# Causal multi-head attention followed by a product-key expert layer

A Trainium2 kernel in raw Bass, and a series of changes to it. Each change is traced through the code, then its result is given.

Each queue except the sync queue, which only loads and stores, runs `iteration(b, late, older, nxt)`, a software pipeline in which four consecutive batches are at different stages: `nxt` is projected and normalised, `b` is attended, `late` has its experts selected, and `older` has its expert outputs weighted and summed. The scalar queue writes two slots of `sims`, the vector queue takes the top keys and pairs from them, and the GpSimd queue builds candidates and gathers between those steps. For the expert weights the vector queue writes `onehot` and `whot`, the tensor queue multiplies them chunk by chunk into the two PSUM banks `G[0]` and `G[1]`, and `apply_weights` multiplies each chunk into `hid`. `Signal` objects turn a batch number and a count into a semaphore threshold, so that waits such as `g_free.value(b, chunk - 1)` order the queues. The first and last iterations pass `None` for batches that do not exist.

## The inputs

The reference program's inputs, by name, type and shape:

~~~text
L0_attn_x: float32 [16, 512, 128]
L0_attn_w_qkv: float32 [384, 128]
L0_attn_w_proj: float32 [128, 128]
L0_attn_q_norm_w: float32 [8]
L0_attn_k_norm_w: float32 [8]
L0_ffn_w_q: float32 [2048, 128]
L0_ffn_keys: float32 [8, 32, 2, 128]
L0_ffn_expert_down: float32 [1024, 128]
L0_ffn_expert_up: float32 [1024, 128]
L0_ffn_norm_w: float32 [128]
~~~

## The kernel

This version passes the check below. Parts that the changes do not touch are left out, as marked.

~~~python
import concourse.bass as bass
from concourse import mybir
from contextlib import ExitStack
from itertools import islice
class Signal:
    def __init__(self, sem, per_batch, seed=0):
        self.sem, self.per_batch, self.seed = sem, per_batch, seed
    def value(self, b, n):
        assert self.seed + n >= 1 or (isinstance(b, int) and b * self.per_batch + self.seed + n >= 1)
        return b * self.per_batch + (self.seed + n)
def attention_then_peer_layer(nc, x, w_qkv, w_proj, q_norm_w, k_norm_w, w_q, keys, expert_down, expert_up,
                              norm_w, rope_table, out):
    fp32, bf16, fp16, u16, i32 = (
        mybir.dt.float32, mybir.dt.bfloat16, mybir.dt.float16, mybir.dt.uint16, mybir.dt.int32)
    ALU, ACT, AX = mybir.AluOpType, mybir.ActivationFunctionType, mybir.AxisListType
    P = 128
    BATCH, T, D = x.shape
    NT = T // P
    NH, HD = 16, 8
    NPAIR = NH // 2
    SLOTS = 8
    SCALE = float(HD) ** -0.5
    H, NK, TOPK = keys.shape[0], keys.shape[1], 8
    NEXP = expert_down.shape[0]
    NHI = NEXP // P
    NCAND = 20
    SAFE_SCORE = 0.0
    LN_EPS, RMS_EPS = 1e-5, 1e-6
    NEG = -1e30
    KC_AT = [0, 512, 1024, 896]
    PCOLS = 1280
    UNITS = 5 * 2
    NG = NH // 4
    ctx = ExitStack()
    with ctx:
        def sb(name, shape, dt):
            return ctx.enter_context(nc.sbuf_tensor(name, shape, dt))
        def pb(name):
            return ctx.enter_context(nc.psum_tensor(name, [P, 512], fp32))
        def sem(name):
            return ctx.enter_context(nc.semaphore(name))
        ident = sb("ident", [P, P], fp32)
        ident_b = sb("ident_b", [P, P], bf16)
        causal = sb("causal", [P, P], bf16)
        cand_no = sb("cand_no", [P, NCAND, TOPK], u16)
        wqkvT = sb("wqkvT", [P, 3 * D], fp32)
        wprojT = sb("wprojT", [P, D], fp32)
        simW = sb("simW", [P, 2, H, NK], fp32)
        downT = sb("downT", [P, NEXP], fp32)
        up = sb("up", [P, NHI, D], fp32)
        normw = sb("normw", [P, 1], fp32)
        far = sb("far", [P, 1], i32)
# ... lines 53 to 117 left out
        S = [pb("S0"), pb("S1")]
        OV = pb("OV")
        A = pb("A")
        F = [pb("F0"), pb("F1")]
        G = [pb("G0"), pb("G1")]
# ... lines 123 to 127 left out
        ROOT_STEPS = 11
# ... lines 129 to 148 left out
        kT_done = signal("kT_done", NT)
        s_ready = signal("s_ready", NG * UNITS)
        exp_done = signal("exp_done", NG * UNITS, 2)
        pv_done = signal("pv_done", NG, 1)
        oT_done = signal("oT_done", NG, 1)
# ... lines 154 to 170 left out
        hid_done = signal("hid_done", NHI, 2)
        dec = signal("dec", 4, 4)
        hot_done = signal("hot_done", 3)
        g_ready = signal("g_ready", 8)
# ... lines 175 to 180 left out
        out_ready = signal("out_ready", 1)
        seeded = [out_stored, sims_done, hid_done, kept, rest_done, stack_done, exp_done, pv_done, oT_done, ln1, dec, ln2, cand_done, top1_done, g_free]
        peak_ready = signal("peak_ready", NT * NH)
        peak_done = signal("peak_done", NT * NH)
# ... lines 185 to 188 left out
        A_USES = [(f"o{g}", [(o_done, g + 1)]) for g in range(NG)]
        A_USES += [("oTn", [(oTn_done, 1)]), ("proj", [(ln1, 1)])]
        C_USES = [("xT", [(xT_done, 1)])]
# ... lines 192 to 194 left out
        F_USES = [("xn", [(xn_done, 1)])]
        F_USES += [(f"sims{t}", [(sims_done, t + 1)]) for t in range(NT)]
        F_USES += [("sel", [(dec, 2)])]
        F_USES += [(f"hid{c}", [(hid_done, c + 1)]) for c in range(NHI)]
        def pass_wait(eng):
            eng.sem_inc(waits_passed, 1)
        def number(uses, use):
            return [name for name, _ in uses].index(use)
        def wait_read(eng, b, uses, i):
            for s, n in uses[i][1]:
                eng.wait_ge(s.sem, s.value(b, n - s.per_batch if i < 0 else n))
        def a_filled(b, use):
            return a_ready.value(b, number(A_USES, use) + 1)
        def wait_a_empty(eng, b, use):
            wait_read(eng, b, A_USES, number(A_USES, use) - 1)
        def bank_c(use):
            return S[number(C_USES, use) % 2]
        def c_filled(b, use):
            return c_ready.value(b, number(C_USES, use) + 1)
        def wait_c_empty(eng, b, use):
            i = number(C_USES, use) - 2
            if i < 0:
                eng.wait_ge(exp_done.sem, exp_done.value(b, 0))
            else:
                wait_read(eng, b, C_USES, i)
        def bank_f(use):
            return F[number(F_USES, use) % 2]
        def f_filled(b, use):
            return f_ready.value(b, number(F_USES, use) + 1)
        def wait_f_empty(eng, b, use):
            wait_read(eng, b, F_USES, number(F_USES, use) - 2)
        SCORES = [[(0, 0, 0)], [(0, 1, 0), (0, 3, 384)], [(0, 2, 0), (1, 2, 256)],
                  [(1, 0, 0)], [(1, 1, 0), (1, 3, 384)]]
        SIMS_UNIT = 4
        WEIGHT_STEPS = list(range(1, 9)) + list(range(13, 29))
        block = ctx.enter_context(nc.Block())
        @block.sync
        def _(sp):
            loads = [
                (wq_raw, w_q.rearrange("(g p) d -> p g d", p=P)),
                (keys_raw, keys.rearrange("(c h) k s d -> (h k) c s d", c=2)),
                (wqkv_raw, w_qkv.rearrange("(g p) d -> p g d", p=P)),
                (wproj_raw, w_proj),
                (down_raw, expert_down.rearrange("(g p) d -> p g d", p=P)),
                (up[:, :, :], expert_up.rearrange("(g p) d -> p g d", p=P)),
                (normw[:, :], norm_w.rearrange("(p a) -> p a", a=1)),
                (qkw[:, 0, :], q_norm_w.rearrange("(a n) -> a n", a=1).to_broadcast([P, HD])),
                (qkw[:, 1, :], k_norm_w.rearrange("(a n) -> a n", a=1).to_broadcast([P, HD])),
                (rope[:, :, :, :], rope_table.rearrange("(t p) c d -> p t c d", p=P)),
            ]
            for dst, src in loads:
                sp.dma_start(dst, src).then_inc(w_loaded, 16)
            def load_xa(b):
                sp.dma_start(xa[:, :, :], x[b].rearrange("(t p) d -> p t d", p=P)).then_inc(xa_loaded.sem, 16)
            def load_xr(b):
                sp.dma_start(xr[:, :, :], x[b].rearrange("(t p) d -> p t d", p=P)).then_inc(xr_loaded.sem, 16)
            def store(b):
                sp.wait_ge(out_ready.sem, out_ready.value(b, 1))
                sp.dma_start(out[b].rearrange("(t p) d -> p t d", p=P), r2[:, :, :]).then_inc(out_stored.sem, 16)
            def next_xa(b):
                sp.wait_ge(c_ready.sem, c_filled(b, "xT"))
                load_xa(b + 1)
            def next_xr(b):
                sp.wait_ge(ln1.sem, ln1.value(b, ln1.per_batch))
                load_xr(b + 1)
            load_xa(0)
            load_xr(0)
            for b in range(2):
                next_xa(b)
                next_xr(b)
            with sp.Fori(2, BATCH - 1) as b:
                next_xa(b)
                store(b - 2)
                next_xr(b)
            for b in range(BATCH - 3, BATCH):
                store(b)
            sp.wait_ge(out_stored.sem, out_stored.value(BATCH - 1, 16))
# ... lines 272 to 337 left out
            def iteration(b, late, older, nxt):
                if late is not None:
                    candidates(late, 0)
                    candidates(late, 1)
                    gather(late, 0)
                    candidates(late, 2)
                    gather(late, 1)
                    candidates(late, 3)
                    gather(late, 2)
                    gather(late, 3)
                if nxt is not None:
                    for half in range(2):
                        rotate(nxt, half)
                        split(nxt, half)
                if late is not None:
                    keep_rows(late)
# ... lines 354 to 362 left out
        def _(act):
            act.wait_ge(w_loaded, 160)
            def normed(b):
                act.wait_ge(f_ready.sem, f_filled(b, "xn"))
                bank = bank_f("xn")
                act.activation(xn[:, :], bank[:, :], ACT.Copy, scale=normw[:, 0:1]).then_inc(xn_done.sem, 1)
            def similarities(b, t):
                act.wait_ge(f_ready.sem, f_filled(b, f"sims{t}"))
                act.wait_ge(top1_done.sem, top1_done.value(b, t - 1))
                bank = bank_f(f"sims{t}")
                act.activation(sims[:, t % 2].rearrange("p s h k -> p (s h k)"), bank[:, :], ACT.Copy)\
                    .then_inc(sims_done.sem, 1)
# ... lines 375 to 401 left out
            def transposed(b, t):
                act.wait_ge(c_ready.sem, c_filled(b, f"Q{t}"))
                act.activation(qT[:, :, t * P:(t + 1) * P], stacked(bank_c(f"Q{t}")), ACT.Copy)\
                    .then_inc(qT_done.sem, 1)
                act.wait_ge(c_ready.sem, c_filled(b, f"K{t}"))
                src = stacked(bank_c(f"K{t}"))
                act.activation(kT[0][0:64, :, t * P:(t + 1) * P], src[0:64], ACT.Copy)
                act.activation(kT[1][64:128, :, t * P:(t + 1) * P], src[64:128], ACT.Copy).then_inc(kT_done.sem, 1)
            def exps(b, g, units):
                act.wait_ge(pv_done.sem, pv_done.value(b, g))
                for u in units:
                    n = g * UNITS + u
                    act.wait_ge(s_ready.sem, s_ready.value(b, n + 1))
                    h = 2 * (u // 5)
                    src = S[n % 2][:, :]
                    if u % 5 == 2:
                        dst = prob[:, h:h + 2, KC_AT[2]:KC_AT[2] + 256]
                        src = src.rearrange("p (h n) -> p h n", h=2)
                    else:
                        h, at = (h + u % 5 // 3, 0 if u % 5 in (0, 3) else 512)
                        dst = prob[:, h, at:at + 512]
                    act.activation(dst, src, ACT.Exp, scale=SCALE).then_inc(exp_done.sem, 1)
            def attended(b, g):
                act.wait_ge(pv_done.sem, pv_done.value(b, g + 1))
                if g:
                    act.wait_ge(a_ready.sem, a_filled(b, f"o{g - 1}"))
                act.activation(oT, OV[:, :], ACT.Copy).then_inc(oT_done.sem, 1)
            def iteration(b, late, older, nxt):
                for g in range(NG):
                    if b is not None:
                        exps(b, g, range(SIMS_UNIT))
                    if late is not None and g < 2:
                        similarities(late, 2 + g)
                    if b is not None:
                        exps(b, g, range(SIMS_UNIT, UNITS))
                        attended(b, g)
                if nxt is not None:
                    act.wait_ge(c_ready.sem, c_filled(nxt, "xT"))
                    act.activation(xT[:, :], bank_c("xT")[:, :], ACT.Copy).then_inc(xT_done.sem, 1)
                    taken_qkv(nxt, 0)
                    taken_qkv(nxt, 1)
                if b is not None:
                    act.wait_ge(a_ready.sem, a_filled(b, "oTn"))
                    act.activation(oTn, A[:, :], ACT.Copy).then_inc(oTn_done.sem, 1)
                if nxt is not None:
                    first_parts(nxt, 0)
                if late is not None:
                    hidden(late, 0)
                    hidden(late, 1)
                if nxt is not None:
                    second_parts(nxt, 0)
                    taken_qkv(nxt, 2)
                    taken_qkv(nxt, 3)
                if late is not None:
                    for c in range(2, NHI):
                        hidden(late, c)
                if nxt is not None:
                    transposed(nxt, 0)
                    transposed(nxt, 1)
                if b is not None:
                    normed(b)
                if nxt is not None:
                    first_parts(nxt, 1)
                if b is not None:
                    similarities(b, 0)
                if nxt is not None:
                    second_parts(nxt, 1)
                if b is not None:
                    similarities(b, 1)
                if nxt is not None:
                    transposed(nxt, 2)
                    transposed(nxt, 3)
            iteration(None, None, None, 0)
            iteration(0, None, None, 1)
            iteration(1, 0, None, 2)
            with act.Fori(2, BATCH - 1) as b:
                iteration(b, b - 1, b - 2, b + 1)
            iteration(BATCH - 1, BATCH - 2, BATCH - 3, None)
            iteration(None, BATCH - 1, BATCH - 2, None)
            iteration(None, None, BATCH - 1, None)
        @block.tensor
        def _(pe):
            pe.wait_ge(w_loaded, 160)
            pe.wait_ge(const_done, 4)
            raw = ([wqkv_raw[:, g, :] for g in range(3)] + [wproj_raw] + [down_raw[:, g, :] for g in range(8)]
                   + [keys_raw[:, c, s, :] for s in range(2) for c in range(2)])
            for bank, quad in zip((S[0], S[1], OV, A), range(4)):
                for i in range(4):
                    last = nc.tensor.transpose(bank[:, i * P:(i + 1) * P], raw[4 * quad + i], ident[:, :])
                last.then_inc(set_tr, 1)
            pe.wait_ge(set_ev, 4)
            for s in range(2):
                for h in range(H):
                    col = (s * H + h) * NK
                    last = nc.tensor.matmul(G[0][:, col:col + NK], wq_raw[:, 2 * h + s, :],
# ... lines 497 to 513 left out
            def transpose_stack(b, t):
                pe.wait_ge(stack_done.sem, stack_done.value(b, t // 2 + 1))
                for side, use in enumerate("QK"):
                    wait_c_empty(pe, b, f"{use}{t}")
                    st = stack[:, side, t % 2].rearrange("p (j h) s d -> p j (h s d)", h=2)
                    for j in range(NPAIR):
                        last = nc.tensor.transpose(stacked(bank_c(f"{use}{t}"))[:, j, :], st[:, j, :], ident_b[:, :])
                    last.then_inc(c_ready.sem, 1)
            def shift_by_maxima(b):
                pe.wait_ge(kT_done.sem, kT_done.value(b, NT))
                wait_a_empty(pe, b, "o0")
                for t in range(NT):
                    keys_up_to = (t + 1) * P
                    for h in range(NH):
                        n = t * NH + h
                        if n:
                            pe.wait_ge(peak_done.sem, peak_done.value(b, n))
                        nc.tensor.matmul(A[:, 0:keys_up_to], qT[:, h // 2, t * P:keys_up_to],
                                         kT[h % 2][:, h // 2, 0:keys_up_to], start=True, stop=False,
                                         skip_group_check=True)
                        nc.tensor.matmul(A[:, t * P:keys_up_to], causal[:, :], ident_b[:, :], start=False,
                                         stop=True, skip_group_check=True).then_inc(peak_ready.sem, 1)
                pe.wait_ge(peak_done.sem, peak_done.value(b, NT * NH))
                for t in range(NT):
                    pe.wait_ge(shift_steps.sem, shift_steps.value(b, 1 + 4 * (t + 1)))
                    if t:
                        pe.wait_ge(shift_added.sem, shift_added.value(b, t))
                    st = shift.rearrange("p (j h) c d -> p j (h c d)", h=2)
                    for j in range(NPAIR):
                        last = nc.tensor.transpose(stacked(A)[:, j, :], st[:, j, :], ident_b[:, :])
                    last.then_inc(shift_turned.sem, 1)
                pe.wait_ge(shift_added.sem, shift_added.value(b, NT))
            def scores(b, g, units):
                if g == 0:
                    pe.wait_ge(kT_done.sem, kT_done.value(b, NT))
                for u in units:
                    n = g * UNITS + u
                    pe.wait_ge(exp_done.sem, exp_done.value(b, n - 1))
                    j = 2 * g + u // 5
# ... lines 553 to 560 left out
            def attend(b, g):
                pe.wait_ge(exp_done.sem, exp_done.value(b, (g + 1) * UNITS))
                pe.wait_ge(oT_done.sem, oT_done.value(b, g))
                if g == 0:
                    pe.wait_ge(ln2.sem, ln2.value(b, 1 - 3 * ln2.per_batch))
                for kc in range(NT):
                    for i in range(4):
                        last = nc.tensor.matmul(
                            OV[32 * i:32 * i + HD + 1, kc * P:T], vp[:, kc, 4 * g + i, :],
                            prob[:, i, KC_AT[kc]:KC_AT[kc] + T - kc * P], start=(kc == 0), stop=(kc == NT - 1),
                            skip_group_check=True)
                last.then_inc(pv_done.sem, 1)
            def transpose_o(b, g):
                pe.wait_ge(oT_done.sem, oT_done.value(b, g + 1))
                wait_a_empty(pe, b, f"o{g}")
                for t in range(NT):
                    last = nc.tensor.transpose(A[:, t * P:(t + 1) * P], oT[:, t * P:(t + 1) * P], ident[:, :])
                last.then_inc(a_ready.sem, 1)
# ... lines 579 to 592 left out
            def project_similarities(b, t):
                bank = bank_f(f"sims{t}")
                wait_f_empty(pe, b, f"sims{t}")
                pe.wait_ge(xn_done.sem, xn_done.value(b, 1))
                nc.tensor.matmul(bank[:, :], xn[:, t * P:(t + 1) * P],
                                 simW[:, :, :, :].rearrange("p s h k -> p (s h k)"), start=True, stop=True)\
                    .then_inc(f_ready.sem, 1)
# ... lines 600 to 612 left out
            def transpose_selection(b):
# ... lines 614 to 622 left out
                last.then_inc(f_ready.sem, 1)
            def weights(b, part):
                chunk, quarter = part // 4, part % 4
                pair, bank = chunk // 4, G[chunk % 2]
                if part % 16 == 0:
                    pe.wait_ge(hot_done.sem, hot_done.value(b, 2 + pair))
                if quarter == 0:
                    pe.wait_ge(g_free.sem, g_free.value(b, chunk - 1))
                for i in range(8 * quarter, 8 * quarter + 8):
                    t = chunk % 4 * 32 + i
                    for w_part in range(3):
                        last = nc.tensor.matmul(bank[:, 16 * i:16 * i + 16], onehot[:, :, pair, t],
                                                whot[:, w_part, :, :, t],
                                                start=(w_part == 0), stop=(w_part == 2))
                if quarter == 3:
                    last.then_inc(g_ready.sem, 1)
            def expert_outputs(b):
                pe.wait_ge(g_free.sem, g_free.value(b, 8))
                batches = min(3, BATCH - b) if isinstance(b, int) else 3
                pe.wait_ge(oT_done.sem, oT_done.value(b, NG * batches))
                for t in range(NT):
                    for c in range(NHI):
                        last = nc.tensor.matmul(OV[:, t * P:(t + 1) * P], hid[:, c, t * P:(t + 1) * P],
                                                up[:, c, :], start=(c == 0), stop=(c == NHI - 1))
                last.then_inc(ffn_ready.sem, 1)
            def iteration(b, late, older, nxt):
                for step in range(NG * UNITS):
                    g, u = step // UNITS, step % UNITS
                    if b is not None:
                        scores(b, g, [u])
                        if u == 1 and g:
                            attend(b, g - 1)
                    if older is not None and step in WEIGHT_STEPS:
                        weights(older, 8 + WEIGHT_STEPS.index(step))
                    if b is not None and u == UNITS - 1 and g:
                        transpose_o(b, g - 1)
                    if late is not None and u == SIMS_UNIT and g < 2:
                        project_similarities(late, 2 + g)
                if late is not None:
                    transpose_selection(late)
                if b is not None:
                    attend(b, NG - 1)
                if nxt is not None:
                    transpose_x(nxt)
                if b is not None:
                    transpose_o(b, NG - 1)
                if nxt is not None:
                    project_qkv(nxt, 0)
                    project_qkv(nxt, 1)
                if b is not None:
                    turn_outputs(b)
                    project_out(b)
                if nxt is not None:
                    project_qkv(nxt, 2)
                    project_qkv(nxt, 3)
                if older is not None:
                    expert_outputs(older)
                if late is not None:
                    hidden_products(late)
                if nxt is not None:
                    transpose_stack(nxt, 0)
                    transpose_stack(nxt, 1)
                if b is not None:
                    transpose_yi(b)
                    project_similarities(b, 0)
                    project_similarities(b, 1)
                if nxt is not None:
                    transpose_stack(nxt, 2)
                if late is not None:
                    for part in range(0, 4):
                        weights(late, part)
                if nxt is not None:
                    transpose_stack(nxt, 3)
                if late is not None:
                    for part in range(4, 8):
                        weights(late, part)
                if nxt is not None:
                    with pe.If(far_scores != 0):
                        shift_by_maxima(nxt)
            iteration(None, None, None, 0)
            iteration(0, None, None, 1)
            iteration(1, 0, None, 2)
            with pe.Fori(2, BATCH - 1) as b:
                iteration(b, b - 1, b - 2, b + 1)
            iteration(BATCH - 1, BATCH - 2, BATCH - 3, None)
            iteration(None, BATCH - 1, BATCH - 2, None)
            iteration(None, None, BATCH - 1, None)
        @block.vector
        def _(dve):
            for s in seeded:
                dve.sem_inc(s.sem, s.seed)
            spare = (SLOTS - 2) * HD
            rows = stack[:, :, :, :, :, :].rearrange("p s t h c d -> p s (t h) (c d)")
            dve.memset(rows[:, 0, :, spare:], 0.0)
            dve.memset(rows[:, 1, :, spare + 3:], 0.0)
            dve.memset(rows[:, 1, :, spare:spare + 3], 1.0)
            dve.memset(kT[0][64:128, :, :], 0.0)
            dve.memset(kT[1][0:64, :, :], 0.0)
            dve.memset(whot[:, :, :, :, :], 0.0)
            dve.memset(vp[:, :, :, HD:HD + 1], 1.0)
            dve.wait_ge(w_loaded, 160)
            for tab, k in ((cosw, 0), (sinw, 1)):
# ... lines 725 to 737 left out
            dve.wait_ge(bound_steps, 4)
            dve.tensor_scalar(far[:, :], most_sq, (SAFE_SCORE / (SCALE * HD)) ** 2, None, ALU.is_gt)\
                .then_inc(bound_steps, 1)
            dve.wait_ge(bound_steps, 5)
# ... lines 742 to 750 left out
            def inverse_root(x, y, t, steps, b, n, beside=()):
                los = iter(beside)
                def step(instruction):
                    instruction.then_inc(steps.sem, 1)
                    for lo in islice(los, 1):
                        one_hot(lo)
                yb = y.bitcast(i32)
                step(dve.tensor_scalar(yb, x.bitcast(i32), 1, None, ALU.logical_shift_right))
                dve.wait_ge(steps.sem, steps.value(b, n + 1))
                step(dve.tensor_scalar(yb, yb, -1.0, float(0x5F3759DF), ALU.mult, ALU.add))
                for k in range(n + 2, n + ROOT_STEPS, 3):
                    dve.wait_ge(steps.sem, steps.value(b, k))
                    step(dve.tensor_tensor(t, x, y, ALU.mult))
                    dve.wait_ge(steps.sem, steps.value(b, k + 1))
                    step(dve.scalar_tensor_tensor(t, t, -0.5, y, ALU.mult, ALU.mult))
                    dve.wait_ge(steps.sem, steps.value(b, k + 2))
                    step(dve.scalar_tensor_tensor(y, t, 1.5, y, ALU.add, ALU.mult))
                dve.wait_ge(steps.sem, steps.value(b, n + ROOT_STEPS))
            def normalise(b, half, older=None, beside=()):
                n = half * (1 + ROOT_STEPS)
                groups = lambda a: a[:, :, :, :, :].rearrange("p s t h d -> p (s t h) d")
                dve.wait_ge(sq_done.sem, sq_done.value(b, 2 * half + 2))
                dve.tensor_reduce(qk_ms[:, 0:64], groups(qk_a), AX.X, ALU.add).then_inc(ms_done.sem, 1)
                dve.wait_ge(ms_done.sem, ms_done.value(b, half + 1))
                dve.tensor_scalar(qk_ms[:, 0:64], qk_ms[:, 0:64], HD * RMS_EPS, None, ALU.add)\
                    .then_inc(qroot.sem, 1)
                dve.wait_ge(qroot.sem, qroot.value(b, n + 1))
                cols = 64
                if older is not None:
                    dve.wait_ge(ln2.sem, ln2.value(older, 4))
                    cols = 64 + NT
                inverse_root(qk_ms[:, 0:cols], qk_rs[:, 0:cols], qk_t[:, 0:cols], qroot, b, n + 1, beside)
                dve.tensor_tensor(groups(qk_n), groups(qk_n), qk_rs[:, 0:64].unsqueeze(2).to_broadcast([P, 64, HD]),
                                  ALU.mult).then_inc(qn_done.sem, 1)
            def shift_by_maxima(b):
# ... lines 786 to 793 left out
                for t in range(NT):
                    dve.wait_ge(shift_steps.sem, shift_steps.value(b, 1 + 4 * t))
                    if t:
                        dve.wait_ge(shift_turned.sem, shift_turned.value(b, t))
                    first, second, third = (shift[:, :, SLOTS - 2, i] for i in range(3))
                    dve.tensor_scalar(first, peak[:, t, :], -1.0, None, ALU.mult).then_inc(shift_steps.sem, 1)
                    dve.wait_ge(shift_steps.sem, shift_steps.value(b, 2 + 4 * t))
                    dve.scalar_tensor_tensor(peak_rest[:, t, :], peak[:, t, :], -1.0, first, ALU.mult,
                                             ALU.subtract).then_inc(shift_steps.sem, 1)
                    dve.wait_ge(shift_steps.sem, shift_steps.value(b, 3 + 4 * t))
# ... lines 804 to 809 left out
                    dve.tensor_tensor(qt, qt, stacked(A), ALU.add).then_inc(shift_added.sem, 1)
            def normalise_o(b, g):
                if g == 0:
                    dve.wait_ge(out_stored.sem, out_stored.value(b, -32))
                dve.wait_ge(a_ready.sem, a_filled(b, f"o{g}"))
                heads = A[:, :].rearrange("p (t h c) -> p t h c", t=NT, h=4)
                dve.reciprocal(rden[:, :, :], heads[:, :, :, HD]).then_inc(rden_done.sem, 1)
                dve.wait_ge(rden_done.sem, rden_done.value(b, g + 1))
                dve.tensor_tensor(o[:, :, 4 * g:4 * g + 4, :], heads[:, :, :, 0:HD],
                                  rden[:, :, :].unsqueeze(3).to_broadcast([P, NT, 4, HD]), ALU.mult)\
                    .then_inc(o_done.sem, 1)
# ... lines 821 to 846 left out
            def norm1_rows(b):
                dve.wait_ge(kept.sem, kept.value(b, 0))
                for t in range(NT):
                    last = dve.tensor_scalar(y_new[:, t, :], r1[:, t, :], mv[0][:, t, 0:1], rs[:, 0, t:t + 1],
                                             ALU.subtract, ALU.mult)
                last.then_inc(ln1.sem, 1)
            def norm2(b):
# ... lines 854 to 859 left out
                dve.tensor_scalar(qk_ms[:, 64:64 + NT], mv[1][:, :, 1], LN_EPS, None, ALU.add)\
                    .then_inc(ln2.sem, 1)
            def norm2_root(b):
                dve.wait_ge(ln2.sem, ln2.value(b, 4))
                inverse_root(qk_ms[:, 64:64 + NT], qk_rs[:, 64:64 + NT], qk_t[:, 64:64 + NT], root_alone,
                             b - (BATCH - 3), 0)
            def norm2_rows(b):
                for t in range(NT):
                    last = dve.tensor_scalar(r2[:, t, :], r2[:, t, :], mv[1][:, t, 0:1],
                                             qk_rs[:, 64 + t:65 + t], ALU.subtract, ALU.mult)
                last.then_inc(out_ready.sem, 1)
            def top_keys(b, t):
                dve.wait_ge(sims_done.sem, sims_done.value(b, t + 1))
                pass_wait(dve)
                for s in range(2):
                    for h in range(H):
                        last = dve.max(out=topv[:, t, s, h, :], in_=sims[:, t % 2, s, h, :])
                last.then_inc(topv_done.sem, 1)
                dve.wait_ge(topv_done.sem, topv_done.value(b, t + 1))
                pass_wait(dve)
                for s in range(2):
                    for h in range(H):
                        last = dve.max_index(topi[:, t, s, h, :], topv[:, t, s, h, :], sims[:, t % 2, s, h, :])
                last.then_inc(top1_done.sem, 1)
            def top_pairs(b, t):
                dve.wait_ge(cand_done.sem, cand_done.value(b, t + 1))
                pass_wait(dve)
                for h in range(H):
                    last = dve.max(out=fsel[:, t, h, :], in_=candv[:, t % 2, h, :])
                last.then_inc(fsel_done.sem, 1)
                dve.wait_ge(fsel_done.sem, fsel_done.value(b, t + 1))
                pass_wait(dve)
                for h in range(H):
                    last = dve.max_index(psel[:, t % 2, h, :], fsel[:, t, h, :], candv[:, t % 2, h, :])
                last.then_inc(top2_done.sem, 1)
                dve.wait_ge(top2_done.sem, top2_done.value(b, t + 1))
                dims = [P, H, NCAND, TOPK]
                dve.tensor_tensor(gat[:, t % 2], psel[:, t % 2].unsqueeze(2).to_broadcast(dims),
                                  cand_no[:, :, :].unsqueeze(1).to_broadcast(dims), ALU.is_equal)\
                    .then_inc(hotc_done.sem, 1)
            def selected(b, t):
                dve.wait_ge(gat_done.sem, gat_done.value(b, 2 * t + 2))
                dve.tensor_reduce(esel[:, t, :].rearrange("p (h k) -> p h k", h=H),
                                  gat[:, t % 2, :, 0:10, :].rearrange("p h c k -> p h k c"), AX.X, ALU.add).then_inc(esel_done.sem, 1)
            def decode(b):
                bank = bank_f("sel")
                flat = lambda a: a.rearrange("p a t -> p (a t)")
                e, w = bank[:, 0:2 * P], bank[:, 2 * P:4 * P]
                w0, w1, w2 = (flat(wpart[:, i]) for i in range(3))
                dve.wait_ge(f_ready.sem, f_filled(b, "sel"))
                dve.tensor_copy(flat(eint[:, :, :]), e)
                dve.tensor_scalar(w0, w, 0.0, None, ALU.max).then_inc(dec.sem, 1)
                dve.wait_ge(dec.sem, dec.value(b, 1))
                dve.tensor_scalar(flat(elo[:, :, :]), flat(eint[:, :, :]), P - 1, None, ALU.bitwise_and)
                dve.tensor_scalar(flat(ehi[:, :, :]), flat(eint[:, :, :]), NEXP - P, None, ALU.bitwise_and)
                dve.scalar_tensor_tensor(flat(wrest[:, :, :]), w, 0.0, w0, ALU.max, ALU.subtract)\
                    .then_inc(dec.sem, 1)
                dve.wait_ge(dec.sem, dec.value(b, 2))
                dve.tensor_copy(w1, flat(wrest[:, :, :])).then_inc(dec.sem, 1)
                dve.wait_ge(dec.sem, dec.value(b, 3))
                dve.tensor_tensor(w2, flat(wrest[:, :, :]), w1, ALU.subtract).then_inc(dec.sem, 1)
            def one_hot(lo):
                dve.tensor_scalar(onehot[:, lo, :, :], elo[:, :, :], float(lo), None, ALU.is_equal)
            def one_hots(los):
                for lo in los:
                    one_hot(lo)
            def hi_one_hots(b):
                for hi in range(NHI):
                    last = dve.tensor_scalar(hot_hi[:, hi, :], ehi[:, :, :].rearrange("p a t -> p (a t)"),
                                             float(hi * P), None, ALU.is_equal)
                last.then_inc(hot_done.sem, 1)
            def weighted_one_hots(b, pair):
                dve.wait_ge(dec.sem, dec.value(b, 4))
                dve.wait_ge(hot_done.sem, hot_done.value(b, 1))
                if pair == 1:
                    dve.wait_ge(g_ready.sem, g_ready.value(b, 4))
                for part in range(3):
                    for i in range(2):
                        rows = slice(64 * i, 64 * i + 64)
                        w = wpart[rows, part, pair, :].unsqueeze(1).to_broadcast([64, NHI, P])
                        last = dve.tensor_tensor(whot[rows, part, i], hot_hi[rows, :, pair * P:pair * P + P], w,
                                                 ALU.mult)
                last.then_inc(hot_done.sem, 1)
            def apply_weights(b, chunk):
                if chunk == 0:
                    dve.wait_ge(hid_done.sem, hid_done.value(b, NHI))
                dve.wait_ge(g_ready.sem, g_ready.value(b, chunk + 1))
                pair, t0 = chunk // 4, chunk % 4 * 32
                h = hid[:, :, :].rearrange("p c (a s t) -> p a s c t", a=2, s=2)[:, pair, :, :, t0:t0 + 32]
                g = G[chunk % 2][:, :].rearrange("p (t s c) -> p s c t", s=2, c=NHI)
                dve.tensor_tensor(h, g, h, ALU.mult).then_inc(g_free.sem, 1)
            def iteration(b, late, older, nxt):
                if older is not None:
                    apply_weights(older, 2)
                if late is not None:
                    top_pairs(late, 0)
                    top_keys(late, 2)
                if older is not None:
                    apply_weights(older, 3)
                    weighted_one_hots(older, 1)
                if late is not None:
                    top_pairs(late, 1)
                    selected(late, 0)
                    top_keys(late, 3)
                if b is not None:
                    normalise_o(b, 0)
                if older is not None:
                    apply_weights(older, 4)
                if late is not None:
                    top_pairs(late, 2)
                    selected(late, 1)
                if older is not None:
                    apply_weights(older, 5)
                if late is not None:
                    top_pairs(late, 3)
                    selected(late, 2)
                if b is not None:
                    normalise_o(b, 1)
                if older is not None:
                    apply_weights(older, 6)
                if late is not None:
                    selected(late, 3)
                if older is not None:
                    apply_weights(older, 7)
                if late is not None:
                    decode(late)
                if b is not None:
                    normalise_o(b, 2)
                hot = (lambda first, last: range(first, last)) if late is not None else (lambda first, last: ())
                one_hots(hot(0, 20))
                if b is not None:
                    normalise_o(b, 3)
                one_hots(hot(20, 30))
                if nxt is not None:
                    normalise(nxt, 0, beside=hot(30, 40))
                else:
                    one_hots(hot(30, 40))
                if b is not None:
                    norm1(b, beside=hot(40, 50))
                else:
                    one_hots(hot(40, 50))
                one_hots(hot(50, 76))
                if older is not None:
                    norm2(older)
                if nxt is not None:
                    normalise(nxt, 1, older, beside=hot(76, 86))
                else:
                    one_hots(hot(76, 86))
                    if older is not None:
                        norm2_root(older)
                if older is not None:
                    norm2_rows(older)
                one_hots(hot(86, P))
                if late is not None:
                    hi_one_hots(late)
                    weighted_one_hots(late, 0)
                if b is not None:
                    top_keys(b, 0)
                if late is not None:
                    apply_weights(late, 0)
                if b is not None:
                    norm1_rows(b)
                    top_keys(b, 1)
                if late is not None:
                    apply_weights(late, 1)
                if nxt is not None:
                    with dve.If(far_scores != 0):
                        shift_by_maxima(nxt)
            iteration(None, None, None, 0)
            iteration(0, None, None, 1)
            iteration(1, 0, None, 2)
            with dve.Fori(2, BATCH - 1) as b:
                iteration(b, b - 1, b - 2, b + 1)
            iteration(BATCH - 1, BATCH - 2, BATCH - 3, None)
            iteration(None, BATCH - 1, BATCH - 2, None)
            iteration(None, None, BATCH - 1, None)
_INS = ["L0_attn_x", "L0_attn_w_qkv", "L0_attn_w_proj", "L0_attn_q_norm_w", "L0_attn_k_norm_w", "L0_ffn_w_q",
        "L0_ffn_keys", "L0_ffn_expert_down", "L0_ffn_expert_up", "L0_ffn_norm_w"]
def rope_constants(seq_len, head_dim, theta):
    import numpy as np
    freqs = theta ** (-np.arange(0, head_dim, 2, dtype=np.float32) / head_dim)
    ang = np.arange(seq_len, dtype=np.float32)[:, None] * freqs.astype(np.float32)[None, :]
    return np.stack([np.cos(ang), np.sin(ang)], axis=1).astype(np.float32)
def kernel(**inputs):
    import numpy as np
    import concourse.bacc as bacc
    from concourse import mybir
    from concourse.bass_utils import run_bass_kernel_spmd
    nc = bacc.Bacc("TRN2", target_bir_lowering=False, num_devices=1)
    arrays = {f"in_{n}": np.ascontiguousarray(inputs[n]) for n in _INS}
    arrays["in_rope"] = rope_constants(inputs["L0_attn_x"].shape[1], inputs["L0_attn_q_norm_w"].shape[0], 32.0)
    args = [nc.dram_tensor(n, a.shape, mybir.dt.from_np(a.dtype), kind="ExternalInput").ap()
            for n, a in arrays.items()]
    out = nc.dram_tensor("out", inputs["L0_attn_x"].shape, mybir.dt.float32, kind="ExternalOutput").ap()
# ... lines 1054 to 1056 left out
~~~

## The check

Each version is built for the chip and then run in the instruction-level simulator with its race detector on. The run must end, and the outputs must be finite and agree with the reference within bounds. A version can fail by a data race (a PSUM bank conflict among them), a semaphore race, a deadlock, NaN or inf, wrong values, a read of memory that it has not written, or a refusal by the build. The simulator fills memory that was never written with NaN and refuses most reads of bytes that still belong to an earlier tile.

## Change 1, to the kernel above

~~~diff
--- before.py
+++ after.py
@@ -24,7 +24,7 @@
     NEXP = expert_down.shape[0]
     NHI = NEXP // P
     NCAND = 20
-    SAFE_SCORE = 0.0
+    SAFE_SCORE = 64.0
     LN_EPS, RMS_EPS = 1e-5, 1e-6
     NEG = -1e30
     KC_AT = [0, 512, 1024, 896]
@@ -226,7 +226,7 @@
         SCORES = [[(0, 0, 0)], [(0, 1, 0), (0, 3, 384)], [(0, 2, 0), (1, 2, 256)],
                   [(1, 0, 0)], [(1, 1, 0), (1, 3, 384)]]
         SIMS_UNIT = 4
-        WEIGHT_STEPS = list(range(1, 9)) + list(range(13, 29))
+        WEIGHT_STEPS = list(range(1, 17)) + list(range(20, 36))
         block = ctx.enter_context(nc.Block())
         @block.sync
         def _(sp):
@@ -460,15 +460,11 @@
                     transposed(nxt, 1)
                 if b is not None:
                     normed(b)
+                    similarities(b, 0)
+                    similarities(b, 1)
                 if nxt is not None:
                     first_parts(nxt, 1)
-                if b is not None:
-                    similarities(b, 0)
-                if nxt is not None:
                     second_parts(nxt, 1)
-                if b is not None:
-                    similarities(b, 1)
-                if nxt is not None:
                     transposed(nxt, 2)
                     transposed(nxt, 3)
             iteration(None, None, None, 0)
@@ -653,7 +649,7 @@
                         if u == 1 and g:
                             attend(b, g - 1)
                     if older is not None and step in WEIGHT_STEPS:
-                        weights(older, 8 + WEIGHT_STEPS.index(step))
+                        weights(older, WEIGHT_STEPS.index(step))
                     if b is not None and u == UNITS - 1 and g:
                         transpose_o(b, g - 1)
                     if late is not None and u == SIMS_UNIT and g < 2:
@@ -688,15 +684,7 @@
                     project_similarities(b, 1)
                 if nxt is not None:
                     transpose_stack(nxt, 2)
-                if late is not None:
-                    for part in range(0, 4):
-                        weights(late, part)
-                if nxt is not None:
                     transpose_stack(nxt, 3)
-                if late is not None:
-                    for part in range(4, 8):
-                        weights(late, part)
-                if nxt is not None:
                     with pe.If(far_scores != 0):
                         shift_by_maxima(nxt)
             iteration(None, None, None, 0)
@@ -949,20 +937,26 @@
                 g = G[chunk % 2][:, :].rearrange("p (t s c) -> p s c t", s=2, c=NHI)
                 dve.tensor_tensor(h, g, h, ALU.mult).then_inc(g_free.sem, 1)
             def iteration(b, late, older, nxt):
+                if late is not None:
+                    top_keys(late, 0)
+                    top_keys(late, 1)
                 if older is not None:
-                    apply_weights(older, 2)
+                    apply_weights(older, 0)
+                    apply_weights(older, 1)
                 if late is not None:
                     top_pairs(late, 0)
                     top_keys(late, 2)
                 if older is not None:
+                    apply_weights(older, 2)
                     apply_weights(older, 3)
                     weighted_one_hots(older, 1)
                 if late is not None:
                     top_pairs(late, 1)
                     selected(late, 0)
+                if b is not None:
+                    normalise_o(b, 0)
+                if late is not None:
                     top_keys(late, 3)
-                if b is not None:
-                    normalise_o(b, 0)
                 if older is not None:
                     apply_weights(older, 4)
                 if late is not None:
@@ -970,18 +964,16 @@
                     selected(late, 1)
                 if older is not None:
                     apply_weights(older, 5)
+                if b is not None:
+                    normalise_o(b, 1)
                 if late is not None:
                     top_pairs(late, 3)
                     selected(late, 2)
-                if b is not None:
-                    normalise_o(b, 1)
                 if older is not None:
                     apply_weights(older, 6)
+                    apply_weights(older, 7)
                 if late is not None:
                     selected(late, 3)
-                if older is not None:
-                    apply_weights(older, 7)
-                if late is not None:
                     decode(late)
                 if b is not None:
                     normalise_o(b, 2)
@@ -992,21 +984,15 @@
                 one_hots(hot(20, 30))
                 if nxt is not None:
                     normalise(nxt, 0, beside=hot(30, 40))
-                else:
-                    one_hots(hot(30, 40))
                 if b is not None:
                     norm1(b, beside=hot(40, 50))
-                else:
-                    one_hots(hot(40, 50))
                 one_hots(hot(50, 76))
                 if older is not None:
                     norm2(older)
                 if nxt is not None:
                     normalise(nxt, 1, older, beside=hot(76, 86))
-                else:
-                    one_hots(hot(76, 86))
-                    if older is not None:
-                        norm2_root(older)
+                elif older is not None:
+                    norm2_root(older)
                 if older is not None:
                     norm2_rows(older)
                 one_hots(hot(86, P))
@@ -1014,14 +1000,7 @@
                     hi_one_hots(late)
                     weighted_one_hots(late, 0)
                 if b is not None:
-                    top_keys(b, 0)
-                if late is not None:
-                    apply_weights(late, 0)
-                if b is not None:
                     norm1_rows(b)
-                    top_keys(b, 1)
-                if late is not None:
-                    apply_weights(late, 1)
                 if nxt is not None:
                     with dve.If(far_scores != 0):
                         shift_by_maxima(nxt)
~~~

The change raises `SAFE_SCORE`, runs all 32 `weights` parts and every `apply_weights` chunk for `older`, moves `top_keys` 0 and 1 to the next iteration's head, groups `similarities`, and drops the `else` calls of `one_hots`. Two things are to be checked: whether every row of `onehot` holds the current batch's selection in every iteration, and whether `g_ready`, `g_free` and `hot_done` let the tensor and vector queues always advance.

`one_hot(lo)` writes one row of `onehot`, and `weights` loads all 128 rows through `onehot[:, :, pair, t]`. Rows 30 to 39 are now written only beside `normalise(nxt, 0, ...)`, rows 76 to 85 only beside `normalise(nxt, 1, ...)`, and rows 40 to 49 only beside `norm1(b, ...)`. In `iteration(BATCH - 1, BATCH - 2, BATCH - 3, None)` there is no `nxt`, so 20 rows for batch `BATCH - 2` are skipped. In `iteration(None, BATCH - 1, BATCH - 2, None)` there is no `b` either, and 30 rows are skipped.

Chunks 0 to 3 occupy steps 1 to 16 and chunks 4 to 7 steps 20 to 35. Each asks for `g_free.value(b, chunk - 1)`, which eight `apply_weights` calls in chunk order supply. Part 16 awaits `hot_done` count 3, raised after `g_ready` count 4 from step 16. The queues advance.

No wait is missed, therefore, but the skipped rows keep comparisons against an earlier batch's `elo`. The last two batches multiply those stale rows into `G`, and their expert weights are wrong.

Verdict: it gives wrong values.

Result: the version gave wrong values.

~~~text
output 0 (16, 512, 128): relative error 2.152e-01 (under 2e-2 is asked for); farthest at (15, 311, 32): 1.434840440750122 for -2.350579023361206
~~~

## Change 2, to the kernel above

~~~diff
--- before.py
+++ after.py
@@ -24,7 +24,7 @@
     NEXP = expert_down.shape[0]
     NHI = NEXP // P
     NCAND = 20
-    SAFE_SCORE = 0.0
+    SAFE_SCORE = 64.0
     LN_EPS, RMS_EPS = 1e-5, 1e-6
     NEG = -1e30
     KC_AT = [0, 512, 1024, 896]
@@ -226,7 +226,7 @@
         SCORES = [[(0, 0, 0)], [(0, 1, 0), (0, 3, 384)], [(0, 2, 0), (1, 2, 256)],
                   [(1, 0, 0)], [(1, 1, 0), (1, 3, 384)]]
         SIMS_UNIT = 4
-        WEIGHT_STEPS = list(range(1, 9)) + list(range(13, 29))
+        WEIGHT_STEPS = [1, 2, 3, 4, 6, 7, 8, 9, 14, 15, 17, 18, 20, 21, 23, 24, 26, 27, 29, 30, 32, 33, 35, 36]
         block = ctx.enter_context(nc.Block())
         @block.sync
         def _(sp):
@@ -686,12 +686,11 @@
                     transpose_yi(b)
                     project_similarities(b, 0)
                     project_similarities(b, 1)
-                if nxt is not None:
-                    transpose_stack(nxt, 2)
                 if late is not None:
                     for part in range(0, 4):
                         weights(late, part)
                 if nxt is not None:
+                    transpose_stack(nxt, 2)
                     transpose_stack(nxt, 3)
                 if late is not None:
                     for part in range(4, 8):
@@ -949,20 +948,26 @@
                 g = G[chunk % 2][:, :].rearrange("p (t s c) -> p s c t", s=2, c=NHI)
                 dve.tensor_tensor(h, g, h, ALU.mult).then_inc(g_free.sem, 1)
             def iteration(b, late, older, nxt):
+                if late is not None:
+                    top_keys(late, 0)
+                    top_keys(late, 1)
                 if older is not None:
-                    apply_weights(older, 2)
+                    apply_weights(older, 0)
+                    apply_weights(older, 1)
                 if late is not None:
                     top_pairs(late, 0)
                     top_keys(late, 2)
                 if older is not None:
+                    apply_weights(older, 2)
                     apply_weights(older, 3)
                     weighted_one_hots(older, 1)
                 if late is not None:
                     top_pairs(late, 1)
                     selected(late, 0)
+                if b is not None:
+                    normalise_o(b, 0)
+                if late is not None:
                     top_keys(late, 3)
-                if b is not None:
-                    normalise_o(b, 0)
                 if older is not None:
                     apply_weights(older, 4)
                 if late is not None:
@@ -1013,13 +1018,9 @@
                 if late is not None:
                     hi_one_hots(late)
                     weighted_one_hots(late, 0)
-                if b is not None:
-                    top_keys(b, 0)
-                if late is not None:
                     apply_weights(late, 0)
                 if b is not None:
                     norm1_rows(b)
-                    top_keys(b, 1)
                 if late is not None:
                     apply_weights(late, 1)
                 if nxt is not None:
~~~

The change raises `SAFE_SCORE`, respaces `WEIGHT_STEPS`, places `transpose_stack(nxt, 2)` after four `weights` parts, and rearranges `top_keys`, `normalise_o` and `apply_weights` in the vector iteration. Two things are to be checked: whether `sims` keeps tiles 0 and 1 intact until the relocated `top_keys` reads them, and whether each chunk of `hid` is multiplied exactly once per batch, with `g_free` rising to match.

`sims[:, t % 2]` has two slots, so tile 2 is the first to overwrite tile 0 and tile 3 the first to overwrite tile 1. `similarities(late, 2)` waits `top1_done.value(b, t - 1)`, count 1, and `similarities(late, 3)` waits count 2. The `max_index` calls of the relocated `top_keys` raise those counts after reading the slots, so both tiles stay intact.

For each batch the vector queue calls `apply_weights(late, 0)` and `apply_weights(late, 1)` at an iteration's tail, then `apply_weights(older, 0)` and `apply_weights(older, 1)` for the same batch at the next head. Ten calls raise `g_free` by 10 for eight chunks, and a quarter of `hid` is multiplied twice.

The tail call for chunk 0 already satisfies `g_free.value(b, 1)`, so at steps 1 to 4 the tensor queue writes chunk 2 into `G[0]`. The repeated `apply_weights(older, 0)` reads `G[0]` and waits for `hid_done` and for `g_ready` count 1, both met one iteration earlier. Nothing orders that read against those matmuls. The Trainium skill's "PSUM — Partial Sum Buffer" page forbids two engines on one bank and quadrant together, so the two could collide in a run on the chip too.

Verdict: it fails with a data race.

Result: the version failed with a data race.

~~~text
PsumBankConflict: PSUM bank conflict (core 0): DVE READ(G0) and the earlier PE WRITE(G0) both use PSUM bank 6, partitions 0-31, and nothing orders them: the earlier instruction is PE instruction #994 and engine DVE is only synchronized with PE instructions through #898. Two engines may not access one 2048-byte PSUM bank within the same 32-partition quadrant at the same time, reads included and whether or not their bytes overlap (here partitions 0-127 on PE and 0-127 on DVE): the bank is one single-ported RAM per partition and the hardware does not arbitrate. On trn2 the NEFF runs to completion and NRT reports TRAINIUM_NC_ERROR_TYPE_PSUM_COLLISION (NRT_EXEC_COMPLETED_WITH_ERR, code 1004), a colliding read can return corrupted data and a colliding Activation or DVE write is mostly dropped; measured for every pairing of a PE write, an Activation read or write and a DVE read or write in one block, clean across quadrants and across banks. Order the two with a semaphore wait, or put them on different banks. (neuron-cc's scheduler fences such pairs, in a pass concourse does not run; Tile serializes the accesses to each PSUM bank.)
[cut]
~~~

## Change 3, to the kernel above

~~~diff
--- before.py
+++ after.py
@@ -24,7 +24,7 @@
     NEXP = expert_down.shape[0]
     NHI = NEXP // P
     NCAND = 20
-    SAFE_SCORE = 0.0
+    SAFE_SCORE = 64.0
     LN_EPS, RMS_EPS = 1e-5, 1e-6
     NEG = -1e30
     KC_AT = [0, 512, 1024, 896]
@@ -226,6 +226,7 @@
         SCORES = [[(0, 0, 0)], [(0, 1, 0), (0, 3, 384)], [(0, 2, 0), (1, 2, 256)],
                   [(1, 0, 0)], [(1, 1, 0), (1, 3, 384)]]
         SIMS_UNIT = 4
+        SELECTION_STEP = 34
         WEIGHT_STEPS = list(range(1, 9)) + list(range(13, 29))
         block = ctx.enter_context(nc.Block())
         @block.sync
@@ -429,11 +430,11 @@
             def iteration(b, late, older, nxt):
                 for g in range(NG):
                     if b is not None:
-                        exps(b, g, range(SIMS_UNIT))
+                        exps(b, g, range(SIMS_UNIT + 2))
                     if late is not None and g < 2:
                         similarities(late, 2 + g)
                     if b is not None:
-                        exps(b, g, range(SIMS_UNIT, UNITS))
+                        exps(b, g, range(SIMS_UNIT + 2, UNITS))
                         attended(b, g)
                 if nxt is not None:
                     act.wait_ge(c_ready.sem, c_filled(nxt, "xT"))
@@ -658,8 +659,8 @@
                         transpose_o(b, g - 1)
                     if late is not None and u == SIMS_UNIT and g < 2:
                         project_similarities(late, 2 + g)
-                if late is not None:
-                    transpose_selection(late)
+                    if late is not None and step == SELECTION_STEP:
+                        transpose_selection(late)
                 if b is not None:
                     attend(b, NG - 1)
                 if nxt is not None:
@@ -929,7 +930,6 @@
                                              float(hi * P), None, ALU.is_equal)
                 last.then_inc(hot_done.sem, 1)
             def weighted_one_hots(b, pair):
-                dve.wait_ge(dec.sem, dec.value(b, 4))
                 dve.wait_ge(hot_done.sem, hot_done.value(b, 1))
                 if pair == 1:
                     dve.wait_ge(g_ready.sem, g_ready.value(b, 4))
@@ -949,12 +949,17 @@
                 g = G[chunk % 2][:, :].rearrange("p (t s c) -> p s c t", s=2, c=NHI)
                 dve.tensor_tensor(h, g, h, ALU.mult).then_inc(g_free.sem, 1)
             def iteration(b, late, older, nxt):
+                if late is not None:
+                    top_keys(late, 0)
+                    top_keys(late, 1)
                 if older is not None:
-                    apply_weights(older, 2)
+                    apply_weights(older, 0)
+                    apply_weights(older, 1)
                 if late is not None:
                     top_pairs(late, 0)
                     top_keys(late, 2)
                 if older is not None:
+                    apply_weights(older, 2)
                     apply_weights(older, 3)
                     weighted_one_hots(older, 1)
                 if late is not None:
@@ -983,13 +988,13 @@
                     apply_weights(older, 7)
                 if late is not None:
                     decode(late)
+                hot = (lambda first, last: range(first, last)) if late is not None else (lambda first, last: ())
+                one_hots(hot(0, 14))
                 if b is not None:
                     normalise_o(b, 2)
-                hot = (lambda first, last: range(first, last)) if late is not None else (lambda first, last: ())
-                one_hots(hot(0, 20))
+                one_hots(hot(14, 30))
                 if b is not None:
                     normalise_o(b, 3)
-                one_hots(hot(20, 30))
                 if nxt is not None:
                     normalise(nxt, 0, beside=hot(30, 40))
                 else:
~~~

The change raises `SAFE_SCORE`, runs `transpose_selection` at step 34, delays `similarities` by two units, removes a `dec` wait, adds `top_keys` and `apply_weights` calls at the vector iteration's head, and shifts `one_hots`. Two things are to be checked: whether `wpart` is complete when `weighted_one_hots` reads it, and whether `topv_done`, `top1_done` and `g_free` rise per batch by the counts their waits assume.

`decode` writes the last third of `wpart` before `hi_one_hots` on the same vector queue. `weighted_one_hots` still waits `hot_done.value(b, 1)`, raised by the last instruction of `hi_one_hots`. That count also covers the earlier `decode` on the same vector queue, so `wpart` is complete without the `dec` wait.

`top_keys(b, 0)` and `top_keys(b, 1)` remain at the iteration's tail, and the next head calls both again for the same batch as `late`. Six calls per batch raise `topv_done` and `top1_done` for four tiles. After the tail of `iteration(0, None, None, 1)` the counts for tiles 0 and 1 are reached, so GpSimd's `candidates(late, 0)`, printed only as a call, is free to combine the top values in `topv[:, 0]`. At the head of `iteration(1, 0, None, 2)`, `dve.max(out=topv[:, t, s, h, :], ...)` rewrites that tile. Its only preceding wait there is `sims_done`, already met; no `cand_done` wait for batch 0 comes before it. Read and write of `topv` are unordered.

`apply_weights` also runs ten times per batch, raising `g_free` by 10 for eight chunks. That needs a non-empty `older`, first present one iteration later.

Verdict: it fails with a data race.

Result: the version failed with a data race.

~~~text
RaceCondition: Single-core race (core 0)
WRITE(topv) without proper synchronization with prior op READ(topv) which is Pool instruction #51, but this WRITE is only synchronized with Pool instructions through #46.
Prior Instruction I-193 :  PL TensorTensor wait:S[i12_done]>=1 out=[dt.float32@candv_set:[[320, 128], [20, 8], [1, 8]]] in=[dt.float32@topv_set:[[512, 128], [8, 8], [0, 8]], dt.float32@topv_set+64:[[512, 128], [1, 64]]] op=AluOpType.add 
Current Instruction I-8469 : DVE Max out=[dt.float32@topv_set:[[512, 128], [1, 8]]] in=[dt.float32@sims_set:[[1024, 128], [1, 32]]] 
~~~

## Change 4, to the kernel above

~~~diff
--- before.py
+++ after.py
@@ -24,7 +24,7 @@
     NEXP = expert_down.shape[0]
     NHI = NEXP // P
     NCAND = 20
-    SAFE_SCORE = 0.0
+    SAFE_SCORE = 64.0
     LN_EPS, RMS_EPS = 1e-5, 1e-6
     NEG = -1e30
     KC_AT = [0, 512, 1024, 896]
@@ -226,7 +226,7 @@
         SCORES = [[(0, 0, 0)], [(0, 1, 0), (0, 3, 384)], [(0, 2, 0), (1, 2, 256)],
                   [(1, 0, 0)], [(1, 1, 0), (1, 3, 384)]]
         SIMS_UNIT = 4
-        WEIGHT_STEPS = list(range(1, 9)) + list(range(13, 29))
+        WEIGHT_STEPS = list(range(1, 17)) + list(range(20, 36))
         block = ctx.enter_context(nc.Block())
         @block.sync
         def _(sp):
@@ -460,15 +460,11 @@
                     transposed(nxt, 1)
                 if b is not None:
                     normed(b)
+                    similarities(b, 0)
+                    similarities(b, 1)
                 if nxt is not None:
                     first_parts(nxt, 1)
-                if b is not None:
-                    similarities(b, 0)
-                if nxt is not None:
                     second_parts(nxt, 1)
-                if b is not None:
-                    similarities(b, 1)
-                if nxt is not None:
                     transposed(nxt, 2)
                     transposed(nxt, 3)
             iteration(None, None, None, 0)
@@ -653,7 +649,7 @@
                         if u == 1 and g:
                             attend(b, g - 1)
                     if older is not None and step in WEIGHT_STEPS:
-                        weights(older, 8 + WEIGHT_STEPS.index(step))
+                        weights(older, WEIGHT_STEPS.index(step))
                     if b is not None and u == UNITS - 1 and g:
                         transpose_o(b, g - 1)
                     if late is not None and u == SIMS_UNIT and g < 2:
@@ -688,10 +684,6 @@
                     project_similarities(b, 1)
                 if nxt is not None:
                     transpose_stack(nxt, 2)
-                if late is not None:
-                    for part in range(0, 4):
-                        weights(late, part)
-                if nxt is not None:
                     transpose_stack(nxt, 3)
                 if late is not None:
                     for part in range(4, 8):
@@ -949,20 +941,25 @@
                 g = G[chunk % 2][:, :].rearrange("p (t s c) -> p s c t", s=2, c=NHI)
                 dve.tensor_tensor(h, g, h, ALU.mult).then_inc(g_free.sem, 1)
             def iteration(b, late, older, nxt):
+                if late is not None:
+                    top_keys(late, 0)
+                    top_keys(late, 1)
                 if older is not None:
                     apply_weights(older, 2)
                 if late is not None:
                     top_pairs(late, 0)
                     top_keys(late, 2)
                 if older is not None:
+                    apply_weights(older, 2)
                     apply_weights(older, 3)
                     weighted_one_hots(older, 1)
                 if late is not None:
                     top_pairs(late, 1)
                     selected(late, 0)
+                if b is not None:
+                    normalise_o(b, 0)
+                if late is not None:
                     top_keys(late, 3)
-                if b is not None:
-                    normalise_o(b, 0)
                 if older is not None:
                     apply_weights(older, 4)
                 if late is not None:
@@ -970,18 +967,16 @@
                     selected(late, 1)
                 if older is not None:
                     apply_weights(older, 5)
+                if b is not None:
+                    normalise_o(b, 1)
                 if late is not None:
                     top_pairs(late, 3)
                     selected(late, 2)
-                if b is not None:
-                    normalise_o(b, 1)
                 if older is not None:
                     apply_weights(older, 6)
+                    apply_weights(older, 7)
                 if late is not None:
                     selected(late, 3)
-                if older is not None:
-                    apply_weights(older, 7)
-                if late is not None:
                     decode(late)
                 if b is not None:
                     normalise_o(b, 2)
@@ -992,21 +987,15 @@
                 one_hots(hot(20, 30))
                 if nxt is not None:
                     normalise(nxt, 0, beside=hot(30, 40))
-                else:
-                    one_hots(hot(30, 40))
                 if b is not None:
                     norm1(b, beside=hot(40, 50))
-                else:
-                    one_hots(hot(40, 50))
                 one_hots(hot(50, 76))
                 if older is not None:
                     norm2(older)
                 if nxt is not None:
                     normalise(nxt, 1, older, beside=hot(76, 86))
-                else:
-                    one_hots(hot(76, 86))
-                    if older is not None:
-                        norm2_root(older)
+                elif older is not None:
+                    norm2_root(older)
                 if older is not None:
                     norm2_rows(older)
                 one_hots(hot(86, P))
@@ -1014,14 +1003,7 @@
                     hi_one_hots(late)
                     weighted_one_hots(late, 0)
                 if b is not None:
-                    top_keys(b, 0)
-                if late is not None:
-                    apply_weights(late, 0)
-                if b is not None:
                     norm1_rows(b)
-                    top_keys(b, 1)
-                if late is not None:
-                    apply_weights(late, 1)
                 if nxt is not None:
                     with dve.If(far_scores != 0):
                         shift_by_maxima(nxt)
~~~

The change raises `SAFE_SCORE`, issues 32 `weights` parts for `older`, removes parts 0 to 3 for `late`, reorders the vector iteration's calls, and drops the `else` calls of `one_hots`. Two things are to be checked: whether `weights` and `apply_weights` handle each chunk exactly once per batch, in matching order, and whether `onehot` is fully rewritten for every batch, the last ones included.

`weights(older, WEIGHT_STEPS.index(step))` covers parts 0 to 31, while `weights(late, part)` still runs for parts 4 to 7. Chunk 1 is therefore produced twice per batch. `apply_weights(older, 2)` stands twice and chunks 0 and 1 are never applied, so `g_ready` rises by 9 and `g_free` by 7.

The line `if part % 16 == 0:` guards the only `hot_done` wait in `weights`. Part 0 used to carry it for `late`; part 4 skips it and waits only `g_free.value(b, 0)`. In `iteration(1, 0, None, 2)` that is met by the seed, and `older` is `None`, so the tensor queue has not yet waited on `hot_done` at all. `weighted_one_hots(late, 0)` writes `whot` and announces it only through `hot_done`. The matmul of part 4 reads `whot[:, w_part, :, :, t]` with nothing ordering it after that write: a race.

`onehot` is a second fault. Without the `else` calls, rows 30 to 39 and 76 to 85 are skipped once `nxt` is `None`, and rows 40 to 49 once `b` is `None`. Those are the closing iterations, long after the race.

Verdict: it fails with a data race.

Result: the version failed with a data race.

~~~text
RaceCondition: Single-core race (core 0)
READ(whot) without proper synchronization with prior op WRITE(whot) which is DVE instruction #526, but this READ is only synchronized with DVE instructions through #475.
Prior Instruction I-9289 : DVE TensorTensor wait:S[hot_done]>=1 out=[dt.bfloat16@whot_set:[[6144, 64], [1, 1024]]] in=[dt.bfloat16@hot_hi_set:[[2048, 64], [256, 8], [1, 128]], dt.bfloat16@wpart_set:[[768, 64], [0, 8], [1, 128]]] op=AluOpType.mult 
Current Instruction I-2960 :  PE Matmult wait:S[g_free]>=2 out=[dt.float32@G1_set:[[512, 128], [1, 16]]] in=[dt.bfloat16@whot_set+32:[[6144, 128], [128, 16]], dt.bfloat16@onehot_set+32:[[32768, 128], [256, 128]]] start_tensor_calc=True stop_tensor_calc=False tile_size=(128, 128) tile_position=(0, 0) 
~~~

## Change 5, to the kernel above

~~~diff
--- before.py
+++ after.py
@@ -24,7 +24,7 @@
     NEXP = expert_down.shape[0]
     NHI = NEXP // P
     NCAND = 20
-    SAFE_SCORE = 0.0
+    SAFE_SCORE = 64.0
     LN_EPS, RMS_EPS = 1e-5, 1e-6
     NEG = -1e30
     KC_AT = [0, 512, 1024, 896]
@@ -226,7 +226,7 @@
         SCORES = [[(0, 0, 0)], [(0, 1, 0), (0, 3, 384)], [(0, 2, 0), (1, 2, 256)],
                   [(1, 0, 0)], [(1, 1, 0), (1, 3, 384)]]
         SIMS_UNIT = 4
-        WEIGHT_STEPS = list(range(1, 9)) + list(range(13, 29))
+        WEIGHT_STEPS = [1, 2, 3, 4, 6, 7, 8, 9, 14, 15, 17, 18, 20, 21, 23, 24, 26, 27, 29, 30, 32, 33, 35, 36]
         block = ctx.enter_context(nc.Block())
         @block.sync
         def _(sp):
@@ -686,12 +686,11 @@
                     transpose_yi(b)
                     project_similarities(b, 0)
                     project_similarities(b, 1)
-                if nxt is not None:
-                    transpose_stack(nxt, 2)
                 if late is not None:
                     for part in range(0, 4):
                         weights(late, part)
                 if nxt is not None:
+                    transpose_stack(nxt, 2)
                     transpose_stack(nxt, 3)
                 if late is not None:
                     for part in range(4, 8):
@@ -949,6 +948,9 @@
                 g = G[chunk % 2][:, :].rearrange("p (t s c) -> p s c t", s=2, c=NHI)
                 dve.tensor_tensor(h, g, h, ALU.mult).then_inc(g_free.sem, 1)
             def iteration(b, late, older, nxt):
+                if late is not None:
+                    top_keys(late, 0)
+                    top_keys(late, 1)
                 if older is not None:
                     apply_weights(older, 2)
                 if late is not None:
@@ -1013,13 +1015,9 @@
                 if late is not None:
                     hi_one_hots(late)
                     weighted_one_hots(late, 0)
-                if b is not None:
-                    top_keys(b, 0)
-                if late is not None:
                     apply_weights(late, 0)
                 if b is not None:
                     norm1_rows(b)
-                    top_keys(b, 1)
                 if late is not None:
                     apply_weights(late, 1)
                 if nxt is not None:
~~~

The change raises `SAFE_SCORE`, spreads `WEIGHT_STEPS` up to step 36, puts four `weights` parts before `transpose_stack(nxt, 2)`, and moves `top_keys` 0 and 1 to the next vector iteration's head. Two things are to be checked: whether both `sims` slots stay unmodified until the moved `top_keys` has read them, and whether the new tensor and vector orders leave no cycle of waits through `hot_done`, `g_ready` and `g_free`.

`similarities(late, 2)` and `similarities(late, 3)` are the first to overwrite `sims` slots 0 and 1. They wait for `top1_done` counts 1 and 2, raised by the `max_index` calls of the moved `top_keys`. Those calls wait on `sims_done` from the previous scalar iteration and run once per batch, so each slot is read intact.

At the tail, `weights(late, 0)` waits for `hot_done` count 2. The vector work before it includes `normalise(nxt, 1, ...)`, whose rows come from `project_qkv(nxt, 2)` and `project_qkv(nxt, 3)`, already issued. `transpose_stack(nxt, 2)` feeds only `transposed(nxt, 2)`, next to last in the scalar iteration. Chunks 0 and 1 need `g_free` from `apply_weights(older, 6)` and `(older, 7)`, both earlier.

At the head, chunks 2 and 3 (steps 1 to 9) need the previous tail's two applies. Part 16 at step 14 needs `g_ready` count 4 from step 9 and similarities issued at step 4. Chunks 5, 6 and 7 at steps 20, 26 and 32 need applies 3, 4 and 5, and `normalise_o(b, 0)` between them uses step 19. Each of these waits points backwards, so they form no cycle. The larger `SAFE_SCORE` raises the bound above which `far` asks for `shift_by_maxima`; exp(64) is about 6e27, finite in fp32.

Verdict: it passes the check.

Result: the version passed the check.
